# A change to a kernel

A Trainium2 kernel in Tile. Each change is traced through the code before it is run; then its result is given, and at the end why.

## The kernel

This version passes the check below. Parts that the changes do not touch are left out, as marked.

~~~python
import math
from contextlib import ExitStack, nullcontext
from types import SimpleNamespace
import numpy as np
import concourse.bass as bass
import concourse.tile as tile
from concourse import bass_isa, mybir
from concourse._compat import with_exitstack
from concourse.masks import make_identity
F32 = mybir.dt.float32
F32R = mybir.dt.float32r
BF16 = mybir.dt.bfloat16
# ... lines 13 to 17 left out
P = 128
NT = 16
NG = 4
GT = 4
GN = GT * P
UT = 2
UN = UT * P
S = 64
# ... lines 26 to 46 left out
def col(K, name, i=0):
    at = COL_AT[name] + i
    return K.cols[:, at : at + 1]
BANKS = {"s": 2, "t": 2, "c1": 1, "c2": 1, "g": 1, "n": 1}
def bank(K, tag, shape, dt=F32):
    if tag == "c":
        K.cturn = not K.cturn
        tag = "c2" if K.cturn else "c1"
    if tag == "1":
        tag = "c1"
    if tag == "2":
        tag = "c2"
    return K.ps.tile(shape, dt, tag=tag, name=f"{tag}_ps", bufs=BANKS[tag])
class Task:
    def __init__(self, steps):
        self.steps = steps
    def step(self):
        return next(self.steps, StopIteration) is not StopIteration
    def finish(self):
        while self.step():
            pass
def interleave(K, units, depth=2, lag=1, rate=1):
    units = iter(units)
    running, more, wait = [], True, 0
    while running or more:
        if more and wait <= 0 and len(running) < depth:
            unit = next(units, None)
            if unit is None:
                more = False
            else:
                running.append(unit)
# ... lines 78 to 80 left out
        for _ in range(rate):
            for tasks in (K.behind, K.beside):
                if tasks and not tasks[0].step():
                    tasks.pop(0)
class Later:
    def __init__(self, K):
        self.__dict__.update(K=K, nc=self, vector=self)
    def __setattr__(self, name, value):
        setattr(self.K, name, value)
    def __getattr__(self, name):
        K = self.__dict__["K"]
        if hasattr(K, name):
            return getattr(K, name)
        if not hasattr(K.nc.vector, name) or name in ENGINES:
            return getattr(K.nc, name)
        def call(*args, **kwargs):
            step = getattr(K.nc.vector, name)(*args, **kwargs)
            in_turn(K, [K.mark, step])
            return step
        return call
ENGINES = ("vector", "scalar", "gpsimd", "tensor", "sync")
def ln_moments(K, pool, xg, own=""):
# ... lines 103 to 105 left out
    mv = pool.tile([P, n, 2], F32, name=f"ln_mv{own}")
# ... lines 107 to 110 left out
def rsqrt(K, pool, v, name):
    out = pool.tile(list(v.shape), F32, name=name)
    K.nc.gpsimd.tensor_tensor(out, v, K.neghalf.to_broadcast(list(v.shape)), ALU.pow)
    return out
def ln_stats(K, pool, xg, own=""):
    mv = ln_moments(K, pool, xg, own)
    rs = pool.tile([P, xg.shape[1]], F32, name="ln_rs")
    K.nc.vector.tensor_scalar(rs, mv[:, :, 1], EPS, None, ALU.add)
    return mv, rsqrt(K, pool, rs, f"ln_rstd{own}")
# ... lines 120 to 123 left out
def ln_apply(K, out, xg, mv, rstd, after=None):
    for t in range(xg.shape[1]):
        step = K.nc.vector.tensor_scalar(
            out[:, t, :], xg[:, t, :], mv[:, t, 0:1], rstd[:, t : t + 1], ALU.subtract, ALU.mult
        )
        if after:
            in_turn(K, [after, step])
    return step
def normed(K, pool, xg, name, tag="", stats=None, after=None):
    mv, rstd = stats or ln_stats(K, pool, xg)
    xn = pool.tile(list(xg.shape), F32, name=name, tag=tag or name)
    K.normed = ln_apply(K, xn, xg, mv, rstd, after)
    return xn
def turned(K, src, tag, dt=F32):
    n = src.shape[1]
    ps = bank(K, tag, [P, n, P], dt)
    for t in range(n):
        K.nc.tensor.transpose(ps[:, t, :], src[:, t, :], K.identr if dt == F32R else K.ident)
    return ps.rearrange("p t k -> p (t k)")
def split(K, pool, src, name, engine=None, bufs=None, after=None):
# ... lines 144 to 150 stand in the diff
        K.mark = first
    K.split_end = (engine or nc.gpsimd).tensor_tensor(lo, src, hi.bitcast(F32), ALU.subtract)
    return hi, lo
def load_split(K, pool, name, shape, src, tmp, tag, after=None, minus=None):
    raw = tmp.tile(shape, F32, name=f"{name}_raw", tag=tag)
    for part, place in src(raw) if callable(src) else ((raw, src),):
        K.nc.sync.dma_start(part, place)
    if minus is not None:
        K.nc.scalar.mul(raw[:, minus, :], raw[:, minus, :], -1.0)
    return split(K, pool, raw, name, after=after)
def mm3(K, ps, w, x, start, stop):
    for i, (a, b) in enumerate(((0, 0), (1, 0), (0, 1))):
        step = K.nc.tensor.matmul(ps, w[a], x[b], start=start and i == 0, stop=stop and i == 2)
# ... lines 164 to 166 left out
def bias_row(K, pool, terms, name, tag="n"):
    nc = K.nc
    ps = bank(K, tag, [P, P])
    for i, (vec, mat) in enumerate(terms):
        nc.tensor.matmul(
            ps, vec.to_broadcast([P, P]), mat, start=(i == 0), stop=(i == len(terms) - 1)
# ... lines 173 to 176 left out
def top2(K, pool, lg, below, name):
# ... lines 178 to 181 left out
    for i in range(2):
# ... lines 183 to 185 left out
        nc.vector.tensor_tensor(s, lg, m.unsqueeze(2).to_broadcast(full), ALU.is_equal)
        nc.vector.tensor_tensor(s, s, K.rank.unsqueeze(1).to_broadcast(full), ALU.mult)
# ... lines 188 to 190 left out
        nc.vector.tensor_tensor(hot, s, ms.unsqueeze(2).to_broadcast(full), ALU.is_equal)
# ... lines 192 to 195 left out
        hots.append(hot)
        tops.append(m)
    return hots, tops
def constants(K, pool):
    nc = K.nc
    K.ident = pool.tile([P, P], F32, name="ident")
    make_identity(nc, K.ident)
    K.identb = pool.tile([P, P], BF16, name="identb")
    nc.vector.tensor_copy(K.identb, K.ident)
    K.pair_mask = pool.tile([P, GT, P], BF16, name="pair_mask")
# ... lines 206 to 208 left out
    K.neghalf = pool.tile([P, 1], F32, name="neghalf")
    nc.vector.memset(K.neghalf, -0.5)
def later_constants(K, pool):
    nc = K.nc
    K.identr = pool.tile([P, P], F32R, name="identr")
    nc.vector.tensor_copy(K.identr, K.ident)
    K.half = pool.tile([P, NCOL], F32, name="half_cols")
    in_turn(K, [K.lat0, nc.vector.tensor_scalar(K.half, K.cols, 0.5, None, ALU.mult)])
    K.rank = pool.tile([P, 8], F32, name="rank")
    for e in range(8):
        nc.vector.memset(K.rank[:, e : e + 1], float(8 - e))
# ... lines 220 to 223 left out
def l0_products(K, out, left, right, hf, tags=("s", "t"), after=None):
    ps = [bank(K, tag, [P, 4, P]) for tag in tags]
    for j in range(4):
        for r in range(2):
            rows = slice(r * S, (r + 1) * S)
            step = K.nc.tensor.matmul(ps[r][:, j, :], left[rows, 4 * hf + j, :], right[rows, 4 * hf + j, :], start=True, stop=True)
            if after is not None:
# ... lines 231 to 236 stand in the diff
        tc.tile_pool(name="l0x_w", bufs=1, reuse_waits="tile") as wp,
        tc.tile_pool(name="l0x_g", bufs=2, reuse_waits="tile") as gp,
        tc.tile_pool(name="l0x_t", bufs=L0_BUFS, reuse_waits="tile") as tp,
    ):
        C = SimpleNamespace(gp=gp, tp=tp, tok={}, keys={}, G={})
        C.A = tuple(wp.tile([P, 16, P], F32R, name=f"A_{n}") for n in ("hi", "lo"))
        C.N = wp.tile([P, 16, P], F32, name="N")
        with tc.tile_pool(name="first", bufs=1, side="right", reuse_waits="tile") as first:
            l0_load(K, C, 0)
            keep_warm(K, bank(K, "1", [P, 512]), WARM_START)
            w = {n: first.tile([P, 8, P], F32, name=n) for n in ("WqT", "WkT", "WvT", "Wo")}
            from_dram = {n: ins[f"L0_xattn_{n}"].rearrange("(c p) d -> p c d", p=P) for n in w}
            half = [slice(4 * hf, 4 * hf + 4) for hf in range(2)]
            gains = wp.tile([P, 2, P], F32, name="gains")
            K.kv_gamma, K.kv_beta = gains[:, 0, :], gains[:, 1, :]
            for hf in range(2):
                nc.sync.dma_start(w["WqT"][:, half[hf], :], from_dram["WqT"][:, half[hf], :])
                nc.scalar.dma_start(w["WkT"][:, half[hf], :], from_dram["WkT"][:, half[hf], :])
                if hf == 0:
                    nc.sync.dma_start(gains, ins["gains"])
            l0_load(K, C, 1)
            K.cols = K.load(K.const, "cols", [P, NCOL], ins["cols"])
            nc.sync.dma_start(w["WvT"], from_dram["WvT"])
            nc.scalar.dma_start(w["Wo"], from_dram["Wo"])
            heads = lambda t, hf, r: t.rearrange("p (c r) d -> p r c d", r=2)[:, r, half[hf], :]
            def take_A(ps, hf, r):
                hi, lo = (heads(a, hf, r) for a in C.A)
                scale = 1.0 / math.sqrt(64.0)
                nc.scalar.activation(hi, ps, AF.Copy, scale=scale)
# ... lines 266 to 272 stand in the diff
            with tc.issue_after(K.projected.ins):
                for hf in range(2):
                    l0_products(K, lambda ps, hf, r: nc.scalar.copy(heads(C.N, hf, r), ps), w["WvT"], w["Wo"], hf, N_TAGS)
        mid_begin(K)
        units = [(q, t, hf, b) for q in range(8) for t in range(2) for hf in range(2) for b in range(2)]
        interleave(K, (Task(l0_unit(K, C, *u)) for u in units), L0_DEPTH, L0_LAG, L0_RATE)
def l0_load(K, C, q):
# ... lines 280 to 288 stand in the diff
    with K.tc.issue_after(K.lat0.ins) if q == 1 else nullcontext():
        mv = ln_moments(K, gp, tok)
    rs = gp.tile([P, GT], F32, name="ln_rs")
    nc.vector.tensor_scalar(rs[0:S, :], mv[0:S, :, 1], EPS, None, ALU.add)
    nc.vector.tensor_scalar(rs[S:P, :], mv[S:P, :, 1], 1.0 + EPS, EPS * EPS, ALU.mult, ALU.add)
    ln_apply(K, tok, tok, mv, rsqrt(K, gp, rs, "ln_rstd"))
    full = [P, GT, P]
    engine = nc.vector if q == 0 else nc.gpsimd
    engine.tensor_tensor(tok, tok, K.kv_gamma.unsqueeze(1).to_broadcast(full), ALU.mult)
    engine.tensor_tensor(tok, tok, K.kv_beta.unsqueeze(1).to_broadcast(full), ALU.add)
    kvT = gp.tile(full, F32, name="kvT", bufs=3)
# ... lines 300 to 305 stand in the diff
        K.turn0, K.lat0 = turn, K.split_end
    tokp = split(K, gp, tok, "tokp", bufs=3)
    C.keys[q] = (kvT, latp, tokp)
def l0_project(K, C, q, n, tag="g"):
    nc = K.nc
    if n == 0:
        C.G[q] = C.gp.tile([P, 4, 16, S], F32, name="G")
    ps = bank(K, tag, [P, 2, 4, S])
    for i in range(2):
        step = mm3(K, ps[:, i, :, :], both(C.A, lambda a: a[:, 2 * n + i, :]), C.keys[q][1], True, True)
    if n == 3:
        K.projected = step
    nc.scalar.copy(C.G[q][:, :, 2 * n : 2 * n + 2, :], ps.rearrange("p h b s -> p b h s"))
def l0_unit(K, C, q, t, hf, b):
    nc, tp = K.nc, C.tp
    n = 4 * t + 2 * hf + b
# ... lines 322 to 324 left out
    if n == 0 and q + 2 < 8:
        l0_load(K, C, q + 2)
        if q == 0:
            for g in range(NG):
                x = K.x[g] = K.const.tile([P, GT, P], F32, name=f"x{g}")
                in_turn(K, [K.tok_step, K.nc.sync.dma_start(x, K.tokens(K.ins["x"], g))])
    if n == 2 and q + 2 < 8:
        l0_inputs(K, C, q + 2)
    if (hf, b) == (0, 0):
        C.Ct = C.gp.tile([P, 16, P], F32, name="Ct", bufs=1)
    Ct = C.Ct
    ps = bank(K, "s", [P, 4, P])
    for j in range(4):
        h = 8 * hf + 2 * j
        nc.tensor.matmul(ps[:, j, :], G[:, bb, h : h + 2, :].rearrange("p h s -> p (h s)"), kvT[:, bb, :], start=True, stop=True)
    nm = tp.tile([P, 4], F32, name="nm")
    K.mark = nc.vector.tensor_reduce(nm, ps, AX.X, ALU.max, negate=True)
    e = tp.tile([P, 4, P], F32, name="e")
    rs = tp.tile([P, 4], F32, name="rs")
    if n % L0_EVERY:
        nc.vector.tensor_tensor(e, ps, nm.unsqueeze(2).to_broadcast([P, 4, P]), ALU.add)
# ... lines 346 to 354 left out
    nc.gpsimd.tensor_tensor(e, e, rs.unsqueeze(2).to_broadcast([P, 4, P]), ALU.mult)
    yield
    ps = bank(K, "t", [P, 4, P])
    for j in range(4):
        nc.tensor.transpose(ps[:, j, :], e[:, j, :], K.ident)
    hi = tp.tile([P, 4, P], F32R, name="pT_hi", bufs=2)
    lo = tp.tile([P, 4, P], F32R, name="pT_lo", bufs=2)
    nc.scalar.copy(hi, ps)
    nc.vector.tensor_tensor(lo, ps, hi.bitcast(F32), ALU.subtract)
    yield
    ps = bank(K, "1", [P, 8, S])
    mm3(K, ps.rearrange("p h s -> p (h s)"), both(tokp, lambda x: x[:, bb, :]), both((hi, lo), lambda x: x.rearrange("p j k -> p (j k)")), True, True)
    nc.scalar.copy(Ct[:, 8 * hf : 8 * hf + 8, b * S : (b + 1) * S], ps)
    if (hf, b) == (1, 1):
        x = K.x[q // 2][:, (q % 2) * 2 + t, :]
        ps = bank(K, "g", [P, P])
        for h in range(16):
            nc.tensor.matmul(ps, Ct[:, h, :], C.N[:, h, :], start=(h == 0), stop=(h == 15))
        nc.vector.tensor_tensor(x, ps, x, ALU.add)
# ... lines 374 to 391 stand in the diff
    q = K.load(gp, "b", [P, 4, P], K.ins["L0_ffn_fc2_q"].rearrange("(c p) d -> p c d", p=P), I32)
    s = K.load(gp, "c", [P, 4, P], K.ins["L0_ffn_fc2_scales"].partition_broadcast(P))
    K.w2 = wp.tile([P, 4, P], F32, name="w2")
    nc.vector.tensor_scalar(K.w2, q, -128.0, 0.25, ALU.add, ALU.mult)
    nc.gpsimd.tensor_tensor(K.w2, K.w2, s, ALU.mult)
    K.b2 = bias_row(K, wp, [(col(K, "L0_ffn_fc2_bias"), K.ident)], "b2")
    nc.vector.tensor_scalar(K.b2, K.b2, 0.5, None, ALU.mult)
    yield
    all3 = gp.tile([P, 3, P], F32, name="w3", tag="d")
    w = {n: all3[:, i, :] for i, n in enumerate(("Wq", "Wk", "Wv"))}
    for n, t in w.items():
        nc.sync.dma_start(t, K.ins[f"L1_xattn_{n}"])
    K.Wo1 = K.load(wp, "Wo1", [P, P], K.ins["L1_xattn_Wo"])
    scale = 1.0 / math.sqrt(128.0)
    K.A1 = wp.tile([P, P], F32, name="A1")
    K.c1 = wp.tile([P, 1], F32, name="c1")
    ps = bank(K, "n", [P, 3, P])
    nc.tensor.matmul(ps[:, 0, :], w["Wq"], w["Wk"], start=True, stop=True)
    nc.tensor.matmul(ps[:, 1, :], w["Wv"], K.Wo1, start=True, stop=True)
    nc.tensor.matmul(ps[:, 2, 0:1], w["Wk"], col(K, "L1_xattn_bq"), start=True, stop=True)
    nc.vector.tensor_scalar(K.A1, ps[:, 0, :], scale, None, ALU.mult)
    K.N1 = wp.tile([P, P], F32, name="N1")
    nc.vector.tensor_copy(K.N1, ps[:, 1, :])
    nc.vector.tensor_scalar(K.c1, ps[:, 2, 0:1], scale, None, ALU.mult)
# ... lines 416 to 422 stand in the diff
    full = [P, GT, P]
    def tile(tag, shape=full, dt=F32, bufs=None):
        return gp.tile(shape, dt, tag=tag, name=tag, bufs=bufs)
    ctx = tile("ctx")
    nc.sync.dma_start(ctx, K.tokens(K.ins["ctx_1024"], g))
    ps = turned(K, ctx, "n")
    K.ctxT[g] = K.const.tile([P, GN], F32, name=f"ctxT{g}")
    nc.scalar.copy(K.ctxT[g], ps)
# ... lines 431 to 435 left out
    ps = turned(K, h, "n")
    hT = tile("b", [P, GN])
    hi, lo = tile("c", [P, GN], F32R), tile("d", [P, GN], F32R)
    nc.scalar.activation(hi, ps, AF.Identity, bias=col(K, "L0_ffn_ln_beta"), scale=col(K, "L0_ffn_ln_gamma"))
# ... lines 440 to 446 left out
    nc.gpsimd.tensor_tensor(xn, xn, K.b2.unsqueeze(1).to_broadcast(full), ALU.add)
# ... lines 448 to 450 left out
        ps = bank(K, W1_TAGS[c % len(W1_TAGS)], [P, GN])
# ... lines 452 to 454 left out
        nc.scalar.activation(th, ps, AF.Tanh, bias=half_col(K, "L0_ffn_fc1_bias", c), scale=half_col(K, "L0_ffn_fc1_scales", c))
# ... lines 456 to 458 left out
    ps = bank(K, "n", full)
# ... lines 460 to 465 left out
    ps = turned(K, qn, "n")
    qT = tile("b", [P, GN])
    nc.scalar.copy(qT, ps)
    yield
    ps = bank(K, "n", [P, GN])
    nc.tensor.matmul(ps, K.A1, qT, start=True, stop=True)
    G = tile("c", [P, GN])
    nc.scalar.activation(G, ps, AF.Identity, bias=K.c1)
    nc.gpsimd.tensor_tensor(xg, xg, K.bo1.unsqueeze(1).to_broadcast(full), ALU.add)
    yield
    ps = bank(K, "n", full)
# ... lines 477 to 480 left out
    ps = bank(K, "n", full)
    nc.tensor.matmul(ps, K.identb, K.pair_mask, start=True, stop=False)
# ... lines 483 to 486 left out
    nc.vector.tensor_reduce(nm, ps, AX.X, ALU.max, negate=True)
# ... lines 488 to 493 left out
    ps = turned(K, e, "n")
    pT = tile("a", [P, GN])
    nc.scalar.copy(pT, ps)
    yield
    ps = bank(K, "n", [P, GN])
# ... lines 499 to 502 left out
    nc.scalar.copy(CT, ps)
    yield
    ps = bank(K, "n", full)
# ... lines 506 to 511 left out
    K.beside.append(Task(l1_ffn_router(K, gp, g)))
def l1_ffn_weights(K, pool, tmp):
    nc, ins = K.nc, K.ins
    K.rt = tmp.tile([P, GT, P], F32R, name="rt")
    nc.gpsimd.memset(K.rt.bitcast(F32), 0.0)
    nc.gpsimd.tensor_copy(K.rt, K.rt.bitcast(F32))
    K.w_r1 = K.load(K.moe_r, "w_r1", [P, 32], ins["L1_ffn_w_r1"])
    K.w_r2 = K.load(K.moe_r, "w_r2", [P, 32], ins["L1_ffn_w_r2"])
    K.w_h2 = K.load(pool, "w_h2", [P, 4], ins["L1_ffn_w_h2"])
    K.w_h1 = pool.tile([P, P], F32, name="w_h1")
    for i in range(4):
        nc.sync.dma_start(K.w_h1[:, 32 * i : 32 * i + 32], ins["L1_ffn_w_h1"])
    K.sw = pool.tile([P, 1], F32, name="sw")
    nc.scalar.activation(K.sw, half_col(K, "L1_ffn_shared_weight"), AF.Tanh)
    nc.vector.tensor_scalar(K.sw, K.sw, 0.5, 0.5, ALU.mult, ALU.add)
    K.rw = pool.tile([P, 1], F32, name="rw")
    nc.vector.tensor_scalar(K.rw, K.sw, -0.5, 0.5, ALU.mult, ALU.add)
    at = COL_AT["L1_ffn_b_r2"]
    K.br2 = bias_row(K, K.moe_r, [(K.cols[:, at : at + 1], K.ident)], "br2")
    yield
    K.w1p = load_split(K, K.moe_1, "w1e", [P, 2, 512], K.chunks(ins["L1_ffn_expert_w1"]), tmp, "y", minus=1)
    yield
    halves = [slice(r * S, (r + 1) * S) for r in range(2)]
    K.ws1p = load_split(
        K, K.moe_1, "ws1", [P, 2, P], lambda raw: [(raw[:, :, half], K.chunks(ins["L1_ffn_w_s1"])) for half in halves],
        tmp, "b", minus=1,
    )
    K.ws2p = load_split(K, pool, "ws2", [P, 384], lambda raw: [(raw[half, :], ins["L1_ffn_w_s2"]) for half in halves], tmp, "c")
    at = COL_AT["L1_ffn_b_s1"]
    K.bs1 = pool.tile([P, 1], F32, name="bs1")
    for half in halves:
        nc.sync.dma_start(K.bs1[half, :], ins["cols"][0:S, at : at + 1])
    K.wf1 = K.load(pool, "wf1", [P, 256], ins["L1_ffn_w_f1"])
    yield
    hi = K.b2p = pool.tile([P, 2, 384], F32R, name="b2r_hi")
    nc.gpsimd.memset(hi.bitcast(F32), 0.0)
    nc.scalar.copy(hi, hi.bitcast(F32))
# ... lines 549 to 555 stand in the diff
    nc.scalar.copy(K.selp, K.selp.bitcast(F32))
    sel = ins["sel"].rearrange("p (c n) -> p c n", n=P)
    for i, tag in enumerate(("b", "c")):
        chunks = slice(i * 3, (i + 1) * 3)
# ... lines 560 to 567 stand in the diff
    raw = K.load(tmp, "d", [P, 2, P], K.chunks(ins["L1_ffn_w_f2"]))
    K.wf2 = pool.tile([P, 2, P], F32, name="wf2")
    nc.gpsimd.tensor_tensor(K.wf2, raw, row.unsqueeze(1).to_broadcast([P, 2, P]), ALU.mult)
    yield
    K.bf2 = pool.tile([P, 1], F32, name="bf2")
    nc.vector.tensor_tensor(K.bf2, col(K, "L1_ffn_b_f2"), half_col(K, "L1_ffn_integration_weight"), ALU.mult)
    K.w2p = load_split(K, K.moe_2, "w2e", [P, 4, 384], K.chunks(ins["L1_ffn_expert_w2"]), tmp, "y")
# ... lines 575 to 578 left out
HSPLIT = lambda nc: nc.scalar.copy
# ... lines 580 to 598 left out
def half_col(K, name, i=0):
    at = COL_AT[name] + i
    return K.half[:, at : at + 1]
def l1_ffn(K, ctx):
    nc, tc = K.nc, K.tc
    with ExitStack() as stack:
        mp = [stack.enter_context(tc.tile_pool(name=f"l1f_m{i}", bufs=1, reuse_waits="tile")) for i in range(MASK_BUFS)]
        C = SimpleNamespace(mp=mp)
        units = [Task(l1_ffn_unit(K, C, g, u)) for g in range(NG) for u in range(GT // UT)]
        tail = K.behind.pop()
        while K.behind:
            K.behind.pop(0).finish()
        for unit in units[:MASK_BUFS]:
            unit.step()
        behind = [Task(l1_ffn_behind(K, ctx, tail))]
        with (
            tc.tile_pool(name="l1f_p", bufs=G_BUFS, reuse_waits="tile") as C.pp,
            tc.tile_pool(name="l1f_g", bufs=2, reuse_waits="tile") as C.gp,
            tc.tile_pool(name="l1f_t", bufs=T_BUFS, reuse_waits="tile") as C.ep,
            tc.tile_pool(name="l1f_hh", bufs=1, reuse_waits="tile") as C.hh,
            tc.tile_pool(name="l1f_mh", bufs=MH_BUFS, reuse_waits="tile") as C.mh,
            tc.tile_pool(name="l1f_h", bufs=2, reuse_waits="tile") as C.h,
            tc.tile_pool(name="l1f_ml", bufs=MH_BUFS, reuse_waits="tile") as C.ml,
        ):
            K.behind.extend(behind)
            interleave(K, units, L1F_DEPTH, L1F_LAG, L1F_RATE)
            for task in behind:
                task.finish()
            K.behind.clear()
def l1_ffn_behind(K, ctx, tail):
    yield from tail.steps
# ... lines 630 to 634 left out
    yield from range(PREP_AT)
    later = Later(K)
    yield from heads_weights(later, prep)
    early = ctx.enter_context(K.tc.tile_pool(name="early", bufs=1, side="right", reuse_waits="tile"))
    tp = ctx.enter_context(K.tc.tile_pool(name="early_t", bufs=1, side="right", reuse_waits="tile"))
    for g in EARLY_CTX:
        yield from heads_context(later if E_LATER else K, early, tp, g, E_TAGS[g])
    K.turned0 = queries(K, tp, 0, 0, ("ctx_hi", "ctx_lo"))
# ... lines 643 to 646 left out
def l1_ffn_router(K, sp, g):
    nc = K.nc
    full = [P, GT, 8]
    tag = ROUTER_TAGS[g == NG - 1]
    xn = normed(K, sp, K.x[g], "xn")
    ps = turned(K, xn, tag)
    xT = K.route.tile([P, GN], F32, name=f"xT{g}")
    nc.scalar.copy(xT, ps)
    yield
    K.xT[g] = xT
    ps = bank(K, tag, [P, P])
# ... lines 658 to 660 left out
    nc.scalar.activation(hr, ps, AF.Gelu, bias=col(K, "L1_ffn_b_r1"))
    yield
    ps = bank(K, tag, full)
    nc.tensor.matmul(ps, hr, K.w_r2, start=True, stop=True)
    lg = sp.tile(full, F32, name="lg")
    nc.vector.tensor_tensor(lg, ps, K.br2[:, 0:8].unsqueeze(1).to_broadcast(full), ALU.add)
# ... lines 667 to 676 left out
        hi = rt[:, :, 64 * k + 8]
# ... lines 678 to 680 left out
    ps = turned(K, rt, tag, F32R)
    rT = K.route.tile([P, GN], F32R, name=f"rT{g}")
    nc.vector.tensor_copy(rT, ps)
    K.rT[g] = rT
def l1_ffn_unit(K, C, g, u):
    nc = K.nc
    tags = EARLY_TAGS if g * (GT // UT) + u < MASK_BUFS else LATE_TAGS
    turn = iter(range(5))
    tok = slice(u * UN, (u + 1) * UN)
    xT = K.xT[g][:, tok]
    rT = K.rT[g][:, tok]
    slot = MASK_BUFS - 1 - (g * (GT // UT) + u) % MASK_BUFS
    mask = C.mp[slot].tile([P, 4, 2, UN], FP8, name="mask")
    cw = C.mp[slot].tile([P, 2, UN], F32, name="cw")
    for c in range(4):
        ps = bank(K, tags[next(turn) % len(tags)], [P, 2, UN])
        for k in range(2):
            nc.tensor.matmul(ps[:, k, :], K.selp[:, 4 * k + c, :], rT, start=True, stop=True)
        nc.scalar.activation(mask[:, c, :, :], ps, AF.Copy, saturate=False)
    ps = bank(K, tags[next(turn) % len(tags)], [P, 2, UN])
    for k in range(2):
        nc.tensor.matmul(ps[:, k, :], K.selp[:, 8 + k, :], rT, start=True, stop=True)
    nc.scalar.copy(cw, ps)
    yield
    gp, ep = C.gp, C.ep
# ... lines 706 to 708 left out
    for it in range(2):
# ... lines 710 to 712 left out
        for c in range(0, 4, 2):
# ... lines 714 to 724 left out
            nc.vector.tensor_tensor(m, h.unsqueeze(2).to_broadcast(full), mask[:, c : c + 2, :, :], ALU.mult)
            HSPLIT(nc)(hi, m)
            nc.vector.tensor_tensor(lo, m, hi.bitcast(F32), ALU.subtract)
            mh.append((hi, lo))
        ps = bank(K, "s", [P, UN])
        for k, part in enumerate(parts):
            mm3(K, ps, both(K.ws1p, lambda w: w[:, k, :]), part, k == 0, k == len(parts) - 1)
        nc.scalar.activation(hs, ps, AF.Gelu, bias=K.bs1)
# ... lines 733 to 737 left out
        be = ep.tile([P, 3, UN], F32, name="be", bufs=T_BUFS)
        ta = ep.tile([P, 3, UN], F32, name="ta", bufs=T_BUFS) if it else None
        def slots(o):
            ps = bank(K, "c", [P, 2, UN])
            cols = slice(o * P, (o + 1) * P)
            for n, (hi, lo) in enumerate(mh):
                for part, x in ((0, hi), (1, hi), (0, lo)):
                    for i in range(2):
                        first, last = (n, i) == (0, 0) and part == 0 and x is hi, (n, i) == (1, 1) and x is lo
                        nc.tensor.matmul(ps, K.w2p[part][:, 2 * n + i, cols], x[:, i, :, :], start=first, stop=last)
                        if first:
# ... lines 749 to 754 left out
        def tanh(out, ps, own, o):
            nc.scalar.activation(out[:, 1:3, :], ps, AF.Tanh, scale=0.5)
            nc.scalar.activation(out[:, 0, :], own, AF.Tanh, bias=half_col(K, "L1_ffn_b_s2", o), scale=0.5)
        own = bank(K, "g", [P, 2, UN])
        for i in range(2):
            shared(own[:, i, :], 1 + i)
        ps = slots(1)
        step = [nc.scalar.activation(be[:, 1:3, :], ps, AF.Softplus)]
        with K.tc.high_priority():
            step.append(nc.scalar.activation(be[:, 0, :], own[:, 0, :], AF.Softplus, bias=col(K, "L1_ffn_b_s2", 1)))
            back = gp.tile([1, 1], F32, name="back")
            step.append(nc.scalar.activation(back, K.sw[0:1, :], AF.Gelu))
        in_turn(K, step)
# ... lines 768 to 770 left out
        tanh(tg, slots(2), own[:, 1, :], 2)
        if it:
            nc.vector.tensor_scalar(tg[:, 0, :], tg[:, 0, :], 1.0, K.sw, ALU.add, ALU.mult)
            nc.vector.scalar_tensor_tensor(tg[:, 1:3, :], tg[:, 1:3, :], 1.0, cw, ALU.add, ALU.mult)
            own = bank(K, "g", [P, UN])
            shared(own, 0)
            tanh(ta, slots(0), own, 0)
        if Y2:
            yield
        step = gp.tile([P, UN], F32, name="step", bufs=STEP_BUFS)
# ... lines 781 to 806 left out
        ps = bank(K, "t", [P, UN])
        nc.tensor.matmul(ps, K.w_h1, xnext, start=True, stop=True)
        ht = gp.tile([P, UN], F32, name="ht")
        nc.scalar.activation(ht, ps, AF.Gelu, bias=col(K, "L1_ffn_b_h1"))
        ps = bank(K, "t", [P, 2, UN])
# ... lines 812 to 816 left out
        ps = bank(K, "t", [P, UN])
        nc.tensor.matmul(ps, K.w_h2[:, 0:1].to_broadcast([P, P]), ht, start=True, stop=True)
        halt = gp.tile([P, UN], F32, name="halt")
        nc.scalar.activation(halt, ps, AF.Tanh, bias=half_col(K, "L1_ffn_b_h2"), scale=0.5)
        nc.vector.tensor_scalar(halt, halt, 1.0, None, ALU.add)
        ps = bank(K, "t", [P, UN])
# ... lines 823 to 831 left out
    ps = bank(K, "t", [P, UT, P])
    for t in range(UT):
        nc.tensor.transpose(ps[:, t, :], xiT[:, t * P : (t + 1) * P], K.ident)
    nc.vector.tensor_tensor(xg, ps, xg, ALU.add)
    if u == GT // UT - 1:
        K.l2ln[g] = ln_stats(K, K.const, K.x[g], g)
# ... lines 838 to 849 left out
FFN_TAGS = "t"
L3_RATE = 2
FFN_TURN = "g"
AHEAD = (2, 2)
# ... lines 854 to 861 stand in the diff
    masks = []
    for name in ("causal", "outside"):
        t = pool.tile([P, S], F32, name=name)
        nc.gpsimd.memset(t, 0.0)
        masks.append(t)
# ... lines 867 to 878 left out
    K.masks = []
    for t, name in zip(masks, ("causal8", "outside8")):
        m = pool.tile([P, 8, S], BF16, name=name)
        nc.vector.tensor_copy(m, t.unsqueeze(1).to_broadcast([P, 8, S]))
        K.masks.append(m)
    K.head = pool.tile([P, 8], F32, name="head")
# ... lines 885 to 895 left out
    K.parity = pool.tile([P, 2], F32, name="parity")
# ... lines 897 to 899 left out
def heads_weights(K, pool):
# ... lines 901 to 904 left out
    K.hw = w
    twice = [w[i]["Wk"].rearrange("p (n f) -> p n f", n=2).unsqueeze(2).to_broadcast([P, 2, 2, S]) for i in range(2)]
    K.wkp = [pool.tile([P, 2, 2, S], F32, name=f"wk{i}") for i in range(2)]
    for i in range(2):
        nc.gpsimd.tensor_copy(K.wkp[i], twice[i])
    K.wvp = [pool.tile([P, 2, P], F32R, name=f"wv_{n}") for n in ("hi", "lo")]
# ... lines 911 to 914 left out
    K.hbo = [
        bias_row(K, pool, [(col(K, f"{b}_xattn_bv"), w[i]["Wo"]), (col(K, f"{b}_xattn_bo"), K.ident)], f"hbo{i}")
# ... lines 917 to 919 left out
    K.hbq = pool.tile([P, 2, 2], F32, name="hbq")
    for i, b in enumerate(HEAD_BLOCKS):
        at = COL_AT[f"{b}_bq2"]
        nc.vector.tensor_scalar(K.hbq[:, i, :], K.cols[:, at : at + 2], 1.0 / math.sqrt(8.0), None, ALU.mult)
def heads_room(K, pool):
    K.hq = [pool.tile([P, 2, GT, 2, S], F32, name=f"hq{i}") for i in range(2)]
    for t in K.hq:
        K.nc.gpsimd.memset(t, 0.0)
def heads_keys(K, pool, i, g, tags):
    nc = K.nc
    kT = pool.tile([P, 2, GT, S], F32, name=f"hk{i}{g}")
    for half in range(2):
        ps = bank(K, tags[half], [P, GT, 2, S])
        w = K.wkp[i][:, half, :, :].rearrange("p r f -> p (r f)")
        step = nc.tensor.matmul(ps.rearrange("p t b s -> p (t b s)"), w, K.ctxT[g], start=True, stop=True)
        if i:
            in_turn(K, [K.l2_last, step])
            K.l2_last = step
        for b in range(2):
            rows = slice(b * S, (b + 1) * S)
            bias = col(K, f"{HEAD_BLOCKS[i]}_bk2", half)[rows, :]
            if i and b in KEY_DVE:
                nc.vector.tensor_scalar(kT[rows, half, :, :], ps[rows, :, b, :], bias, None, ALU.add)
            else:
                nc.scalar.activation(kT[rows, half, :, :], ps[rows, :, b, :], AF.Identity, bias=bias)
    K.hk[i][g] = kT
def heads_context(K, pool, tp, g, tags):
# ... lines 947 to 954 left out
    for b in range(0, 2 * GT, 2):
        if b % GT == 0:
            full = [P, GT, 2, S]
            ctx = K.ctxT[g].rearrange("p (b s) -> p b s", s=S)[:, b : b + GT, :].unsqueeze(2).to_broadcast(full)
            hi = tp.tile(full, F32R, name="ctx_hi", bufs=1)
            lo = tp.tile(full, F32R, name="ctx_lo", bufs=1)
            nc.scalar.copy(hi, ctx)
            nc.vector.tensor_tensor(lo, ctx, hi.bitcast(F32), ALU.subtract)
        ps = bank(K, tags[2], [P, 2, 2, P])
# ... lines 964 to 966 left out
        nc.vector.tensor_tensor(
            hv[:, b : b + 2, :, :, :, 0:8].rearrange("p b n j r d -> p (b n j) r d"),
            ps.rearrange("p b n (j r d) -> p (b n j) r d", r=2, d=8),
            K.parity.unsqueeze(1).unsqueeze(3).to_broadcast([P, 32, 2, 8]), ALU.mult,
        )
        yield
def heads_pools(K, stack, i, side):
    b = HEAD_BLOCKS[i]
    return SimpleNamespace(**{
        n: stack.enter_context(K.tc.tile_pool(name=f"{b}_{n}", bufs=bufs, side=at, reuse_waits="tile"))
        for n, bufs, at in (("op", 2, "left"), ("gp", 2, "left"), ("ep", EP[i], side), ("pp", PP[i], side))
    }, kp=K.kp)
def heads_xattn(K, i, after, pools):
    C = SimpleNamespace(i=i, w=K.hw[i], after=after, **vars(pools))
    C.inputs = [Task(heads_inputs(K, C, g)) for g in range(NG)]
    interleave(K, (Task(heads_tile(K, C, g, t)) for g in range(NG) for t in range(GT)), DEPTH[i], HX_LAG, L3_RATE if i else HX_RATE)
def queries(K, pool, i, g, tags=("hqn", "hqnT")):
    qn = normed(K, pool, K.x[g], "hqn", tag=tags[0], stats=None if i else K.l2ln[g], after=K.queried if g and not i else None)
    ps = turned(K, qn, QN[i])
    qnT = pool.tile([P, GT, 2, S], F32, name="hqnT", tag=tags[1])
    K.nc.scalar.copy(qnT, ps.rearrange("p (t b s) -> p t b s", b=2, s=S))
    return qnT
def heads_inputs(K, C, g):
    nc, gp, w = K.nc, C.gp, C.w
    first = (C.i, g) == (0, 0)
    qnT = K.turned0 if first else queries(K, gp, C.i, g)
# ... lines 993 to 996 left out
    if C.i == 0 and g not in EARLY_CTX:
        yield from heads_context(K, K.late_v, gp, g, CTX_TAGS)
# ... lines 999 to 1001 left out
    for b in range(2):
        rows = slice(b * S, (b + 1) * S)
        for half in range(2):
            step = nc.tensor.matmul(ps[rows, half, :, :], w["Wq"][:, half * S : (half + 1) * S], qnT[:, :, b, :], start=True, stop=True)
    if first:
        keep_warm(K, bank(K, "g", [P, 512]), 16, step)
# ... lines 1008 to 1012 left out
def heads_tile(K, C, g, t):
# ... lines 1014 to 1017 left out
    if (C.i, g, t) == (0, 1, 0):
        K.behind.append(Task(K.l2w))
    if t == AHEAD[C.i] and g + 1 < NG:
        K.behind.insert(0, C.inputs[g + 1])
# ... lines 1022 to 1024 left out
    step = nc.gpsimd.tensor_tensor(
        kb, K.hk[C.i][g][:, :, t, :].unsqueeze(2).to_broadcast(full),
        K.head.unsqueeze(1).unsqueeze(3).to_broadcast(full), ALU.mult,
    )
    if C.i:
        in_turn(K, [K.l2bo_step, step])
# ... lines 1031 to 1034 left out
    for half in range(2):
# ... lines 1036 to 1039 left out
        nc.vector.tensor_reduce(nm[:, heads], ps, AX.X, ALU.max, negate=True)
        nc.vector.tensor_tensor(e[:, heads, :], ps, nm[:, heads].unsqueeze(2).to_broadcast([P, 8, S]), ALU.add)
    nc.scalar.activation(e, e, AF.Exp)
    yield
# ... lines 1044 to 1055 stand in the diff
    for j in (4, 5, 6, 7, 0, 1, 2, 3):
        for b in range(2):
            values = nc.tensor.matmul(
                po[b * S : (b + 1) * S, j, :, :].rearrange("p r d -> p (r d)"),
# ... lines 1060 to 1066 left out
    nc.vector.tensor_tensor(
        o[:, t, :].rearrange("p (h d) -> p h d", d=8), flat[:, :, 0:8],
        rs.unsqueeze(2).to_broadcast([P, 16, 8]), ALU.mult,
    )
    ends = LAST_ENDS[C.i] if g == NG - 1 else (GT,)
    if t + 1 not in ends:
        return
    n = t + 1 - max((end for end in ends if end <= t), default=0)
# ... lines 1075 to 1081 stand in the diff
    nc.scalar.copy(oT, ps)
    step = nc.gpsimd.tensor_tensor(xg, xg, K.hbo[C.i].unsqueeze(1).to_broadcast([P, n, P]), ALU.add)
    if C.i == 0 and g < NG - 1:
        in_turn(K, [K.kb_step, step])
# ... lines 1086 to 1090 left out
    C.after(g, tiles)
def scales(K, pool, amax, n, top, name):
    nc = K.nc
    nc.vector.tensor_scalar(amax, amax, 1e-8, None, ALU.max)
    sc = pool.tile([P, n], F32, name=f"{name}_sc")
    nc.vector.reciprocal(sc, amax)
    nc.vector.tensor_scalar(sc, sc, float(top), None, ALU.mult)
# ... lines 1098 to 1109 stand in the diff
def codes(K, chunks, scale):
    nc = K.nc
    steps = []
    for i in range(0, len(chunks), 2):
        pair = chunks[i : i + 2]
        if scale is None:
# ... lines 1116 to 1120 left out
def load_table(K, pool, func, src):
    out = pool.tile([1, 1], F32, name="table")
    K.nc.scalar.activation(out, src[0:1, 0:1], func)
def keep_warm(K, ps, n, after=None):
    cols = ps.shape[-1]
    moving = K.pair_mask.rearrange("p t k -> p (t k)")
    for _ in range(n):
        step = K.nc.tensor.matmul(ps, K.identb, moving[:, :cols], start=True, stop=True)
        if after is not None:
            in_turn(K, [after, step])
        after = step
    return after
def in_turn(K, steps):
    for a, b in zip(steps, steps[1:]):
        order = mybir.DependencyInfo(mybir.DependencyClass.NoSync, mybir.DependencyReason.DATA)
        K.tc.add_manual_dep(b.ins, a.ins.name, order, reason="order of issue")
def l2_ffn_weights(K, wp):
    nc = K.nc
    W_inT = K.load(wp, "W_inT", [P, 4, P], K.chunks(K.ins["L2_ffn_W_in"]))
    W_out = K.W_out = K.load(wp, "W_out", [P, 4, P], K.chunks(K.ins["L2_ffn_W_out"]))
    for t, name in ((W_inT, "wi"), (W_out, "wo")):
        yield
        amax = wp.tile([P, 4], F32, name=f"{name}_amax")
        nc.vector.tensor_reduce(amax, t, AX.X, ALU.max, apply_absolute_value=True)
        sc, inv = scales(K, wp, amax, 4, 127, name)
        for c in range(4):
            codes(K, [t[:, c, :]], sc[:, c : c + 1])
            if t is W_out:
                nc.vector.tensor_scalar(t[:, c, :], t[:, c, :], inv[:, c : c + 1], None, ALU.mult)
        if t is W_inT:
            K.wi_inv = inv
    yield
    K.w_in = wp.tile([P, 512], BF16, name="w_in")
    nc.vector.tensor_copy(K.w_in, turned(K, W_inT, "n"))
    K.l2bo = bias_row(K, wp, [(col(K, "L2_ffn_b_out"), K.ident)], "l2_bo")
def l2_ffn_inputs(K, g, tiles):
    nc, gp = K.nc, K.l2xp
    if tiles.start == 0:
        K.l2x[g] = gp.tile([P, GT, P], F32, name=f"l2_xn{g}")
    xg, xn = K.x[g][:, tiles, :], K.l2x[g][:, tiles, :]
    ln_apply(K, xn, xg, *ln_stats(K, gp, xg))
    at = 2 * g + tiles.start // 2
    nc.vector.tensor_reduce(K.l2am[:, at : at + 1], xn, AX.XY, ALU.max, apply_absolute_value=True)
# ... lines 1164 to 1167 left out
CODES_LATE = (2, 3)
W3_AT = 3
ODD_ACT = 1
AM_SPLIT = 1
# ... lines 1172 to 1178 stand in the diff
    load_table(K, wp, AF.Gelu, sc)
    both_inv = wp.tile([P, 4], F32, name="both_inv")
    nc.vector.tensor_scalar(both_inv, K.wi_inv, inv, None, ALU.mult)
    am = wp.tile([P, 4 * NG], F32, name="h_am")
    nc.vector.memset(am, 0.0)
    K.l2h = []
    steps = codes(K, [K.l2x[g] for g in range(NG)], sc)
    in_turn(K, steps)
    K.l2codes = steps[0]
    for g in range(NG):
# ... lines 1189 to 1192 left out
        nc.scalar.copy(hi, ps)
        nc.vector.tensor_tensor(lo, ps, hi, ALU.subtract)
        h = wp.tile([P, 4, GN], F32, name=f"l2_h{g}", tag=f"l2_h{g}")
        for c in range(4):
            ps = bank(K, ("s", "c")[c % 2], [P, GN])
            for i, part in enumerate((hi, lo)):
                K.l2_last = nc.tensor.matmul(ps, K.w_in[:, c * P : (c + 1) * P], part, start=(i == 0), stop=(i == 1))
            nc.scalar.activation(h[:, c, :], ps, AF.Gelu, bias=col(K, "L2_ffn_b_in", c), scale=both_inv[:, c : c + 1])
            n = 1 if g == NG - 1 and c > AM_SPLIT else 2
# ... lines 1202 to 1208 stand in the diff
    for g, h in enumerate(K.l2h):
        K.l2h[g] = tiles = [h[:, :, t * P : (t + 1) * P] for t in range(GT)]
        if g not in L2_SCALAR:
            for x in tiles[2:]:
                if ODD_ACT:
                    nc.scalar.activation(x, x, AF.Copy, scale=sc)
            steps += codes(K, tiles[:2], sc)
            steps += codes(K, tiles[2:], None if ODD_ACT else sc)
        else:
            for x in tiles:
                nc.scalar.activation(x, x, AF.Copy, scale=sc)
            if g not in CODES_LATE:
                steps += codes(K, tiles, None)
    in_turn(K, steps)
def l2_ffn_output(K, g, tag):
    nc, h = K.nc, K.l2h[g]
    if g in CODES_LATE:
        steps = codes(K, h, None)
        in_turn(K, [K.l3_first] + steps)
# ... lines 1228 to 1232 left out
    for t in range(0, GT, OUT_TILES):
        tiles = slice(t, t + OUT_TILES)
        nc.vector.scalar_tensor_tensor(K.x[g][:, tiles, :], ps[:, tiles, :], K.l2inv, K.x[g][:, tiles, :], ALU.mult, ALU.add)
    yield
def l3_ffn_weights(K, pool, tmp):
    parts = []
    for name, n, src in (("gate", 8, "L3_ffn_gate_w"), ("W3", 1024, "L3_ffn_weight")):
        hi, lo = (pool.tile([P, n], F32R, name=f"{name}_{part}") for part in ("hi", "lo"))
        raw = tmp.tile([P, n], F32, name=f"{name}_raw")
        K.nc.sync.dma_start(raw, K.ins[src])
        in_turn(K, [K.normed, K.nc.vector.tensor_copy(hi, raw)])
        K.nc.gpsimd.tensor_tensor(lo, raw, hi.bitcast(F32), ALU.subtract)
        parts.append((hi, lo))
    K.gate, K.W3 = parts
def l3_ffn(K, gp, tp, g, tiles, tags):
    nc = K.nc
    n = tiles.stop - tiles.start
    full = [P, n, 8]
    xg = K.x[g][:, tiles, :]
# ... lines 1252 to 1255 left out
    for t in range(n):
        turn = nc.tensor.transpose(ps[:, t, :], xn[:, t, :], K.ident)
    ps = ps.rearrange("p t k -> p (t k)")
    xT = tuple(gp.tile([P, GN], F32R, name=f"l3_xT_{part}")[:, : n * P] for part in ("hi", "lo"))
    nc.scalar.copy(xT[0], ps)
# ... lines 1261 to 1267 stand in the diff
    for t in range(n):
        mm3(K, ps[:, t, :], tokens(t), K.gate, True, True)
    lg = gp.tile([P, GT, 8], F32, name="l3_lgs")[:, :n, :]
    nc.vector.tensor_copy(lg, ps)
# ... lines 1272 to 1278 left out
    nc.vector.tensor_tensor(hot2, hot2, e2.unsqueeze(2).to_broadcast(full), ALU.mult)
    nc.vector.tensor_tensor(hot1, hot1, hot2, ALU.add)
    nc.vector.tensor_tensor(hot1, hot1, den.unsqueeze(2).to_broadcast(full), ALU.mult)
    yield
    for t in range(n):
        x = xg[:, t, :]
        y = tp.tile([P, 8, P], F32, name="l3_y")
        for half in range(2):
# ... lines 1287 to 1293 left out
            elif g == NG - 1:
                for e in range(4):
                    nc.vector.scalar_tensor_tensor(x, ps[:, e, :], weights[:, e : e + 1], x, ALU.mult, ALU.add)
            else:
                nc.vector.tensor_tensor(y[:, 4:8, :], ps, weights.unsqueeze(2).to_broadcast([P, 4, P]), ALU.mult)
            yield
        adder = nc.gpsimd if g < NG - 1 else nc.vector
        if g < NG - 1:
# ... lines 1302 to 1305 left out
    nc.sync.dma_start(K.tokens(K.out, g)[:, tiles, :], xg)
@with_exitstack
def fused_kernel(ctx: ExitStack, tc: tile.TileContext, ins: dict, out: bass.AP):
    nc = tc.nc
    K = SimpleNamespace(nc=nc, tc=tc, ins=ins, out=out, behind=[], beside=[], cturn=0)
    const = K.const = ctx.enter_context(tc.tile_pool(name="const", bufs=1))
    K.ps = ctx.enter_context(tc.tile_pool(name="ps", bufs=1, space=bass.MemoryType.PSUM))
    def load(pool, name, shape, src, dt=F32, queue=None):
        t = pool.tile(shape, dt, name=name, tag=name)
        (queue or nc.sync).dma_start(t, src)
# ... lines 1316 to 1319 left out
    K.x = [None] * NG
    K.l2ln = [None] * NG
    K.ctxT = [None] * NG
    K.hv = [None] * NG
    K.hk = [[None] * NG, [None] * NG]
    K.moe_stack = ExitStack()
    K.route, K.moe_1, K.moe_2, K.moe_3, K.moe_r = (
        K.moe_stack.enter_context(tc.tile_pool(name=n, bufs=1, reuse_waits="tile")) for n in ("route", "moe_1", "moe_2", "moe_3", "moe_r")
    )
    K.xT, K.rT = {}, {}
    constants(K, const)
# ... lines 1331 to 1333 left out
    with ExitStack() as inner:
        late, late_k, K.late_v, x_pool = (
            inner.enter_context(tc.tile_pool(name=n, bufs=1, reuse_waits="tile")) for n in ("late", "late_k", "late_v", "l2_x")
# ... lines 1337 to 1341 left out
        K.l2am = x_pool.tile([P, 2 * NG], F32, name="x_am")
        nc.gpsimd.memset(K.l2am, 0.0)
        K.kp = ctx.enter_context(tc.tile_pool(name="kp", bufs=KB_BUFS, side="right", reuse_waits="tile"))
        wp = ctx.enter_context(tc.tile_pool(name="l3f_w", bufs=1, side="right", reuse_waits="tile"))
        with ExitStack() as stack:
            l2_pools = heads_pools(K, stack, 0, "right")
            K.l3w = wp, stack.enter_context(tc.tile_pool(name="l3f_raw", bufs=1, reuse_waits="tile"))
            heads_xattn(K, 0, lambda g, tiles: l2_ffn_inputs(K, g, tiles), l2_pools)
            for task in K.behind:
                task.finish()
            K.behind.clear()
# ... lines 1353 to 1355 left out
        with tc.tile_pool(name="l2f", bufs=2, reuse_waits="tile") as gp:
# ... lines 1357 to 1360 left out
            for g in range(KEYS_FIRST, NG):
                keys(g)
        Task(l2_ffn_output(K, 0, "t")).finish()
        K.behind.extend(Task(l2_ffn_output(K, g, "t")) for g in range(1, NG))
        ffn = []
        def after(g, tiles):
            if not ffn:
                for task in K.behind:
                    task.finish()
                l2_stack.close()
                for n in ("l3f", "l3f_t"):
                    ffn.append(ctx.enter_context(tc.tile_pool(name=n, bufs=2, side="right", reuse_waits="tile")))
            K.behind.append(Task(l3_ffn(K, *ffn, g, tiles, LAST_TAGS if tiles.stop == GT and g == NG - 1 else FFN_TAGS)))
        heads_xattn(K, 1, after, head_pools)
        for task in K.behind:
            task.finish()
def _arranged(inputs):
# ... lines 1378 to 1381 left out
    rows = []
    for name, n in COLS:
# ... lines 1384 to 1390 left out
        rows.append(full.reshape(n, P))
    out = {"cols": np.concatenate(rows).T}
# ... lines 1393 to 1395 left out
    for rows, n in ((slice(0, S), "ln1"), (slice(S, P), "ln2")):
        out["gains"][rows, 0], out["gains"][rows, 1] = a[f"L0_xattn_{n}_g"], a[f"L0_xattn_{n}_b"]
# ... lines 1398 to 1443 left out
~~~

## The check

Each version is built for the chip and then run in the instruction-level simulator with its race detector on. The run must end, and the outputs must be finite and agree with the reference within bounds. A version can fail by a data race, a semaphore race, a deadlock, NaN or inf, wrong values, a read of memory that it has not written, or a refusal by the build. The simulator fills memory that was never written with NaN and refuses most reads of bytes that still belong to an earlier tile. Tile gives a tile its slot at its first write; tiles of one tag take their slots in the order in which the code first writes them, while other ready work may be reordered; a deadlock over slots is found when the kernel is built. The race detector takes semaphore waits and drains, with what follows from them, as order. Queue order serves between TensorE's matmuls and transposes, except in the row-tile case below; on another engine it does not order a compute instruction's write after an earlier compute instruction's read, whatever the distance. It also counts as data races, when nothing orders them, two engines on one PSUM bank and 32-partition quadrant, reads included; two matmuls from different row tiles of one tiling mode into one bank and quadrant; and two Pool instructions in which different Q7 cores both read or both write the same 16 partitions, the cores being counted from each operand's start partition. A wait on an engine's compute instruction covers its earlier compute instructions. Most reads of SBUF or PSUM bytes last written under another tensor's name are refused, padding included.

## Change 1, to the kernel above

~~~diff
--- before.py
+++ after.py
@@ -144,7 +144,7 @@
     nc = K.nc
     hi = pool.tile(list(src.shape), F32R, name=f"{name}_hi", bufs=bufs)
     lo = pool.tile(list(src.shape), F32R, name=f"{name}_lo", bufs=bufs)
-    first = nc.vector.tensor_copy(hi, src)
+    first = nc.scalar.copy(hi, src) if isinstance(K, Later) else nc.vector.tensor_copy(hi, src)
     if after:
         in_turn(K, [after, first])
     if not isinstance(K, Later):
@@ -231,6 +231,7 @@
                 in_turn(K, [after, step])
     for r in range(2):
         out(ps[r], hf, r)
+    return step
 def l0_xattn(K):
     nc, tc, ins = K.nc, K.tc, K.ins
     with (
@@ -266,7 +267,9 @@
                 nc.vector.scalar_tensor_tensor(lo, ps, scale, hi.bitcast(F32), ALU.mult, ALU.subtract)
             l0_inputs(K, C, 0)
             for hf in range(2):
-                l0_products(K, take_A, w["WqT"], w["WkT"], hf, after=K.turn0 if hf else None)
+                step = l0_products(K, take_A, w["WqT"], w["WkT"], hf, after=K.turn0 if hf else None)
+                if hf == 0:
+                    in_turn(K, [keep_warm(K, bank(K, "1", [P, 512]), 6, step), K.turned0_first])
                 for n in range(4 * hf, 4 * hf + 4):
                     l0_project(K, C, 0, n, "gn"[n % 2])
             l0_inputs(K, C, 1)
@@ -280,9 +283,7 @@
     tok = C.tok[q] = C.gp.tile([P, GT, P], F32, name="kv_tok")
     for rows, name, queue in ((slice(0, S), "ctx_1024", K.nc.sync), (slice(S, P), "x", K.nc.scalar)):
         batches = K.ins[name].rearrange("(b s) d -> s b d", s=S)
-        step = queue.dma_start(tok[rows, :, :], batches[:, GT * q : GT * (q + 1), :])
-        if queue is K.nc.sync:
-            K.tok_step = step
+        K.tok_step = (queue if q < 2 else K.nc.sync).dma_start(tok[rows, :, :], batches[:, GT * q : GT * (q + 1), :])
 def l0_inputs(K, C, q):
     nc, gp = K.nc, C.gp
     tok = C.tok[q]
@@ -300,6 +301,8 @@
     ps = bank(K, "1", full)
     for b in range(GT):
         turn = nc.tensor.transpose(ps[:, b, :], tok[:, b, :], K.ident)
+        if b == 0:
+            K.turned0_first = turn
     nc.scalar.copy(kvT, ps)
     latp = split(K, gp, kvT[:, :, S : 2 * S], "latT", nc.vector)
     if q == 0:
@@ -374,18 +377,19 @@
         if q % 2 == 1 and t == 1:
             K.behind.append(Task(mid_group(K, q // 2)))
 L0_EVERY = 11
-MOE_AT = 28
+MID_AT = 40
+MOE_AT = 14
 L0_RATE = 3
 def mid_begin(K):
     nc, tc = K.nc, K.tc
     K.mid = ExitStack()
     wp = K.midw = K.mid.enter_context(tc.tile_pool(name="mid_w", bufs=1, side="right", reuse_waits="tile"))
     K.midp = K.mid.enter_context(tc.tile_pool(name="mid", bufs=1, side="right", reuse_waits="tile"))
-    K.behind.append(Task(mid_weights(K, wp, K.midp)))
+    K.behind.append(Task(mid_weights(Later(K), wp, K.midp)))
 def mid_weights(K, wp, gp):
     nc = K.nc
-    later_constants(K, K.const)
-    yield
+    later_constants(K.K, K.const)
+    yield from range(MID_AT)
     q = K.load(gp, "a", [P, 512], K.ins["L0_ffn_fc1_q"], I32)
     K.w1 = wp.tile([P, 512], F32R, name="w1")
     nc.vector.tensor_scalar(K.w1, q, -128.0, None, ALU.add)
@@ -416,7 +420,7 @@
     yield
     K.bo1 = bias_row(K, wp, [(col(K, "L1_xattn_bv"), K.Wo1), (col(K, "L1_xattn_bo"), K.ident)], "bo1")
     yield from range(MOE_AT)
-    yield from l1_ffn_weights(Later(K), K.moe_3, gp)
+    yield from l1_ffn_weights(K, K.moe_3, gp)
 def mid_group(K, g):
     nc, gp = K.nc, K.midp
     xg = K.x[g]
@@ -549,7 +553,7 @@
     raw = K.load(tmp, "a", [P, 384], ins["b2r"])
     for k, own in enumerate(halves):
         low = slice(64 * k + 32, 64 * k + 64)
-        nc.vector.tensor_copy(hi[own, k, :], raw[own, :])
+        nc.scalar.copy(hi[own, k, :], raw[own, :])
         nc.vector.tensor_tensor(hi[low, k, :], raw[low, :], hi[low, k, :].bitcast(F32), ALU.subtract)
     K.selp = K.moe_1.tile([P, 10, P], F32R, name="selp")
     nc.gpsimd.memset(K.selp.bitcast(F32), 0.0)
@@ -560,8 +564,8 @@
         raw = K.load(tmp, tag, [P, 3, P], sel[:, chunks, :])
         n = 3 if i == 0 else 1
         for k, own in enumerate(halves):
-            nc.vector.tensor_copy(K.selp[own, 4 * k + 3 * i : 4 * k + 3 * i + n, :], raw[own, :n, :])
-    nc.vector.tensor_copy(K.selp[:, 8:10, :], raw[:, 1:3, :])
+            nc.scalar.copy(K.selp[own, 4 * k + 3 * i : 4 * k + 3 * i + n, :], raw[own, :n, :])
+    nc.scalar.copy(K.selp[:, 8:10, :], raw[:, 1:3, :])
     yield
     row = bias_row(K, pool, [(col(K, "L1_ffn_integration_weight"), K.ident)], "iw")
     nc.vector.tensor_scalar(row, row, 0.5, None, ALU.mult)
@@ -854,8 +858,9 @@
 LAST_ENDS = ((2, 4), (2, 4))
 LAST_TAGS = "scgt"
 HEAD_BLOCKS = ("L2", "L3")
-WARM = ((0, 0, 0, 0), (0, 0, 2, 4))
+WARM = {(0, 3, 2): 2, (0, 3, 3): 4, (1, 0, 0): 3, (1, 0, 1): 3, (1, 3, 2): 2, (1, 3, 3): 4}
 WARM_END = 2
+WARM_TURN = {(1, 2, 2): 6}
 WARM_START = 8
 def heads_constants(K, pool):
     nc = K.nc
@@ -1044,12 +1049,14 @@
     pT = C.pp.tile([P, 8, P], F32, name="hpT")
     for n in range(2):
         ps = bank(K, TURN[C.i], [P, 4, P])
+        if n == 0:
+            keep_warm(K, ps.rearrange("p j k -> p (j k)"), WARM_TURN.get((C.i, g, t), 0))
         for j in range(4):
             h = n * 8 + 2 * j
             turn = nc.tensor.transpose(ps[:, j, :], e[:, h : h + 2, :].rearrange("p h k -> p (h k)"), K.ident)
         nc.scalar.copy(pT[:, n * 4 : n * 4 + 4, :], ps)
     yield
-    warm = WARM[C.i][t] if g == NG - 1 else 0
+    warm = WARM.get((C.i, g, t), 0)
     if warm:
         keep_warm(K, bank(K, "s", [P, 512]), warm, turn)
     po = bank(K, AV[C.i][t % len(AV[C.i])], [P, 8, 2, 9])
@@ -1075,7 +1082,7 @@
     yield
     tiles = slice(t + 1 - n, t + 1)
     xg = K.x[g][:, tiles, :]
-    if warm and t == GT - 1:
+    if warm and (g, t) == (NG - 1, GT - 1):
         keep_warm(K, bank(K, "s", [P, 512]), WARM_END, values)
     ps = turned(K, o[:, tiles, :], QN[C.i])
     oT = C.op.tile([P, GN], F32, name="hoT")[:, : n * P]
@@ -1098,12 +1105,14 @@
     inv = pool.tile([P, n], F32, name=f"{name}_inv")
     nc.vector.reciprocal(inv, sc)
     return sc, inv
-def global_amax(K, pool, per_group, name):
+def global_amax(K, pool, per_group, name, warm=0):
     nc = K.nc
     one = pool.tile([P, 1], F32, name=f"{name}_one")
     nc.vector.tensor_reduce(one, per_group, AX.X, ALU.max)
     ps = bank(K, "g", [P, P])
-    nc.tensor.matmul(ps, one.to_broadcast([P, P]), K.ident, start=True, stop=True)
+    step = nc.tensor.matmul(ps, one.to_broadcast([P, P]), K.ident, start=True, stop=True)
+    if warm:
+        keep_warm(K, bank(K, "s", [P, 512]), warm, step)
     out = pool.tile([P, 1], F32, name=f"{name}_all")
     nc.vector.tensor_reduce(out, ps, AX.X, ALU.max)
     return out
@@ -1172,7 +1181,7 @@
 OUT_TILES = 2
 def l2_ffn_hidden(K, gp):
     nc, wp = K.nc, K.l2p
-    amax = global_amax(K, wp, K.l2am, "x")
+    amax = global_amax(K, wp, K.l2am, "x", 12)
     for xg in K.x:
         K.l2bo_step = nc.gpsimd.tensor_tensor(xg, xg, K.l2bo.unsqueeze(1).to_broadcast([P, GT, P]), ALU.add)
     sc, inv = scales(K, wp, amax, 1, 32767, "x")
@@ -1202,7 +1211,7 @@
             if n == 1 or c % 2:
                 nc.vector.tensor_reduce(am[:, 4 * g + c : 4 * g + c + 1], h[:, c + 1 - n : c + 1, :], AX.XY, ALU.max, apply_absolute_value=True)
         K.l2h.append(h)
-    amax = global_amax(K, wp, am, "h")
+    amax = global_amax(K, wp, am, "h", 5)
     sc, K.l2inv = scales(K, wp, amax, 1, 32767, "h")
     load_table(K, wp, AF.Exp, amax)
     steps = []
@@ -1261,7 +1270,7 @@
     nc.vector.tensor_tensor(xT[1], ps, xT[0].bitcast(F32), ALU.subtract)
     yield
     ps = bank(K, FFN_TURN if g < NG - 2 else QN[1], [P, 512])
-    if tiles.stop == GT and g >= NG - 2:
+    if tiles.stop == GT and g >= 1:
         keep_warm(K, ps[:, 64:512], 3, turn)
     ps = ps[:, : n * 8].rearrange("p (t e) -> p t e", e=8)
     tokens = lambda t: both(xT, lambda x: x[:, t * P : (t + 1) * P])
~~~

### Trace

1. The hunks in order:
- `split`: under `Later`, the rounding copy into `hi` moves from VectorE to ScalarE. Same SBUF tiles.
- `l0_products` returns its last matmul.
- `l0_xattn`: after the `hf == 0` products, six warming matmuls go into `bank(K, "1", [P, 512])`, tag c1. A new edge runs from the last of them to `K.turned0_first`.
- `l0_load`: from q = 2 both input DMAs go on sync, and `tok_step` is now the x-row DMA.
- `l0_inputs`: stores the b = 0 transpose as `K.turned0_first`.
- `MID_AT` 40, `MOE_AT` 14; `mid_weights` receives `Later(K)` and passes its own K on.
- `b2r_hi` and `selp` copies move to ScalarE.
- `WARM` becomes a dict; `WARM_TURN` warms inside a turning bank. `global_amax` gets warming in tag s. The L3 warming condition widens to g >= 1.

2. `split`. `hi` is written by `nc.scalar.copy(hi, src)` and read by the Pool subtraction through `hi.bitcast(F32)`. Both are accesses to pool tiles, so the dependency is tracked. A ScalarE SBUF to SBUF copy is legal. `after` is None for the `load_split` calls printed in `l1_ffn_weights`, so no cross-engine NoSync edge arises there. The body of `heads_weights` around 911 is left out.

3. The new edge in `l0_xattn`. The trace order up to it is:
   a. `keep_warm(K, bank(K, "1", [P, 512]), WARM_START)`: eight matmuls into c1 tile W0.
   b. `l0_inputs(K, C, 0)`: `ps = bank(K, "1", full)`, c1 tile T0, with transposes b = 0..3 into it, then `nc.scalar.copy(kvT, ps)`.
   c. `l0_products(..., hf=0, after=None)`: tiles on tags s and t.
   d. `keep_warm(K, bank(K, "1", [P, 512]), 6, step)`: c1 tile W1, six matmuls k1..k6, with k1 after `step` and each later one after its predecessor.
   e. `in_turn(K, [k6, K.turned0_first])`.
 `bank` maps "1" to "c1", and `BANKS` gives c1 one buffer, so W0, T0 and W1 share one slot.

4. Which way does the edge in (e) point? `in_turn` takes pairs (a, b) and calls `add_manual_dep(b.ins, a.ins.name, ...)`, so b follows a. The use `in_turn(K, [after, step])` inside `keep_warm` has the same sense. With a = k6 and b = the first transpose, the transpose must be issued after k6. It was traced earlier, so this edge runs against code order.

5. Which transpose is meant? `K.turned0_first` is set at every `l0_inputs` call when b == 0. At hf == 0 only `l0_inputs(K, C, 0)` has run; `l0_inputs(K, C, 1)` is called after the loop. So it is the q = 0 transpose, the first write of T0.

6. Can k1 be written before T0? Following the slot: W0 takes c1 first and is released after its eight matmuls, since nothing reads it. The next tile of tag c1 in code order is T0, whose first write is the b = 0 transpose. W1 comes after it. Tiles of a tag are first written in code order, and the slot passes on only when its earlier tile is released. T0 is released after its four transposes and the copy to kvT. Hence k1 waits for the kvT copy, which waits for the b = 0 transpose.
 The edge adds: b = 0 transpose waits for k6, k6 for k5, down to k1. The circle is: transpose 0 → k6 → k1 → release of T0 → kvT copy → transpose 0. It is closed.

7. Could `bank` have given another tag? The alternation `K.cturn` applies only to tag "c"; "1" is always "c1". Could some other c1 tile in between loosen it? `l0_products` uses its default tags s and t there, and `l0_project` with "gn" is traced after (e). None does. Being NoSync does not help either: the edge is still an order of issue, and both ends sit on TensorE.

8. The rest of that place: k1 after `step` is harmless, because the hf = 0 products need only the weights and s and t slots. `after=K.turn0 if hf else None` makes the hf = 1 products follow transpose 3, so they too would be stuck behind the circle.

9. `l0_load`: the x DMAs at `q == 0, n == 0` follow `l0_load(K, C, 2)`, where both loads are on sync, so `K.tok_step` is a sync instruction and the pair shares a queue. The edge is forward. Tiles are unchanged.

10. `mid_weights(Later(K), ...)`. `K.nc` is the Later object; `K.K` is in its `__dict__`, so `later_constants` gets the real K. `nc.sync`, `nc.tensor`, `nc.gpsimd` and `nc.scalar` fall through to the real engines by `name in ENGINES`. `nc.vector.tensor_scalar` goes to `call`, which needs `K.mark`. Each `l0_unit` sets it at its `tensor_reduce`; after 40 behind-steps at three a round, about 13 rounds, it exists. Assignments such as `K.w1 =` land on the real K by `__setattr__`. Edges from mark run forward.

11. Does the delay leave a mid group without weights? `K.behind` is a list worked from index 0, and `mid_group` is appended behind `mid_weights`; `K.w1`, `K.A1` and `K.rt` are traced first. The added delay is 39 − 14 = 25 steps, about eight rounds of 64 units' work. Groups 0 to 2 still have room for their routers. Exact depth and lag are left out.

12. `b2r_hi` and `selp`: `raw[own, :]` and `hi[own, k, :]` share start partitions 0 or 64; the memset precedes as before, and the later subtraction reads what ScalarE wrote, a tracked dependency.

13. `WARM_TURN`: six matmuls with `start=True` fill the 512 columns of the turning bank, then four transposes overwrite all of them. A count of 0 emits nothing. The same tile and engine are used, so TensorE order serves; the Trainium skill's PSUM page says matmuls land in issue order. `global_amax`: [P, 512] fp32 is one 2 KiB bank of tag s, no reader, released after the last matmul; its edge is forward. L3 warming writes columns 64 to 511, while the gate products use at most 32 columns, each beginning with start=True.

14. Weighing: the only fault found is the circle of step 6, through the single c1 buffer and the backward edge onto the q = 0 transpose. It does not depend on timing. The forecast is that the build finds the scheduler stuck over the c1 slot, before any simulation.

Verdict before the run: it deadlocks (chance of passing: 7 in 100).

### Result

The version deadlocked.

~~~text
DeadlockException: Deadlock detected!
Tile kv_tok_336 (needed by I-337, InstDMACopy from kernel.py::286) is waiting for a slot of tag 'kv_tok' (without tag= or offset=, a tile's tag is its name) of pool 'l0x_g' (bufs=2); all of that tag's slots are held by kv_tok_104, kv_tok_126.
If the tiles on a line above must be live at the same time, raise bufs= for their tag or give some of them another tag.
  line 1449, in kernel: with tile.TileContext(nc, schedule_with_timeline_sim=True) as tc:
~~~

## Trying a fix

Step 6 found it. Transpose 0 never issues, so `kv_tok_104` stays held, with `kv_tok_126` holding the other of two slots. `kv_tok_336`, for DMA I-337 at line 286, is therefore refused. Warming must precede the q = 0 inputs in code order as well.

~~~diff
--- before.py
+++ after.py
@@ -266,9 +266,10 @@
                 nc.scalar.activation(hi, ps, AF.Copy, scale=scale)
                 nc.vector.scalar_tensor_tensor(lo, ps, scale, hi.bitcast(F32), ALU.mult, ALU.subtract)
-            l0_inputs(K, C, 0)
             for hf in range(2):
                 step = l0_products(K, take_A, w["WqT"], w["WkT"], hf, after=K.turn0 if hf else None)
                 if hf == 0:
-                    in_turn(K, [keep_warm(K, bank(K, "1", [P, 512]), 6, step), K.turned0_first])
+                    warmed = keep_warm(K, bank(K, "1", [P, 512]), 6, step)
+                    l0_inputs(K, C, 0)
+                    in_turn(K, [warmed, K.turned0_first])
                 for n in range(4 * hf, 4 * hf + 4):
                     l0_project(K, C, 0, n, "gn"[n % 2])
~~~

The c1 tiles now come in the order start warming, six warming matmuls, transposes, and the added edge runs forward. The first products need only weights and free s and t slots. `K.turn0` and the q = 0 keys still exist before their uses. Tile counts and space stay the same. The remaining risk is the rest of the change, notably the delayed weights under `Later` and its moved copies, which the deadlock kept from running. Chance of passing: 84 in 100.

The patched version passed the check.

The pass confirms that moving `l0_inputs(K, C, 0)` behind the warming clears the deadlock; it was not run on a chip. The patch cures the fault and keeps all that the change set out to do, giving up only the old code order of the q = 0 inputs. "Warming must precede" is too strong: another tag would break the slot circle too, untried here. The shared slot now implies the edge. No hunk was tested alone.

## Why change 1 failed

A slot goes to tiles of one tag in code order, by the check's terms, so an edge that makes an earlier tile's first write wait for a later tile of a single-slot tag closes a circle. Before the change no warming tile stood behind the q = 0 `ps`, and the printed edge there, `after=K.turn0`, ran forward to the hf = 1 products.

On a chip. The build stops while the instructions are being ordered, so no program exists and nothing reaches a chip.

The trace in hindsight. Steps 3 to 6 decided it, and their counts hold: eight starting matmuls, six warming ones, four transposes. One detail is off: step 14 forecasts "stuck over the c1 slot", while the message names a tag that backs up behind the circle. Step 11's "still have room for their routers" rests on left-out depth and lag and is a guess; step 2 leaves the body of `heads_weights` open. The patched version passes with every other hunk in place, so the open points of steps 2 and 9 to 13 do not fail this check. The trace named no second fault, and none showed.

To carry over. When an added ordering edge points at an instruction traced earlier, check whether the new instruction, or one that it waits for, needs a slot that is released only after that earlier instruction; the slot the build names may be one further back.
